# A change to a kernel

A Trainium2 kernel in Tile for eight cores. Each change is traced through the code before it is run; then its result is given, and at the end why.

## The inputs

From the reference program:

~~~python
kernel_name = 'mk_adj_ffn_d1_adj_r2_be54ae'
_drawn_inputs = setup_float32
def setup_float32(seed: int=0):
    np.random.seed(seed)
    _w = jnp.asarray
    def _rec_inputs():
        import jax
        import jax.numpy as jnp
        _gk = jax.random.key(0)
        x = -0.000125 + 0.9999 * jax.random.normal(jax.random.fold_in(_gk, 1), (16, 512, 256), jnp.float32)
        _a = jax.random.bernoulli(jax.random.fold_in(_gk, 2), 0.015625, (512, 512))
        _a = jnp.logical_or(_a, jnp.swapaxes(_a, -1, -2))
        _a = jnp.logical_or(_a, jnp.eye(512, dtype=bool))
        _af = _a.astype(jnp.float32)
        adj = _af
        return (x, adj)
    x, adj = _rec_inputs()
    def _L0_gnn_setup():
        import jax, jax.numpy as jnp
        import numpy as np
        ALPHA = 0.2
        key = jax.random.key(0)
        k0, k1, k2, k3 = jax.random.split(key, 4)
        B, N, C, F = (64, 512, 256, 256)
        x = jax.random.normal(k0, (B, N, C), dtype=jnp.float32)
        W = jax.random.normal(k1, (C, F), dtype=jnp.float32) * (1.414 / np.sqrt(C + F))
        a = jax.random.normal(k2, (2 * F, 1), dtype=jnp.float32) * (1.414 / np.sqrt(2 * F + 1))
        beta = jnp.ones((1,), dtype=jnp.float32)
        mask = (jax.random.uniform(k3, (N, N)) < 0.3).astype(jnp.float32)
        return {'x': x, 'W': W, 'a': a, 'beta': beta, 'mask': mask}
    _L0_gnn_all = _L0_gnn_setup()
    _L0_gnn_in = {k: v for k, v in _L0_gnn_all.items() if k in ('W', 'a', 'beta')}
    del _L0_gnn_all
    def _L0_ffn_setup():
        import jax, jax.numpy as jnp
        import numpy as np
        B, S, D, DFF, E, K = (4, 1024, 256, 512, 8, 2)
        key = jax.random.key(0)
        ks = jax.random.split(key, 5)
        x = jax.random.normal(ks[0], (B, S, D), dtype=jnp.float32)
        Wg = jax.random.normal(ks[1], (D, E), dtype=jnp.float32) * 0.02
        bg = jnp.zeros((E,), dtype=jnp.float32)
        W1 = jax.random.normal(ks[2], (E, D, 2 * DFF), dtype=jnp.float32) * 0.02
        b1 = jnp.zeros((E, 2 * DFF), dtype=jnp.float32)
        W2 = jax.random.normal(ks[3], (E, DFF, D), dtype=jnp.float32) * 0.02
        b2 = jnp.zeros((E, D), dtype=jnp.float32)
        return {'x': x, 'Wg': Wg, 'bg': bg, 'W1': W1, 'b1': b1, 'W2': W2, 'b2': b2}
    _L0_ffn_all = _L0_ffn_setup()
    _L0_ffn_in = {k: v for k, v in _L0_ffn_all.items() if k in ('Wg', 'bg', 'W1', 'b1', 'W2', 'b2')}
    del _L0_ffn_all
    return {'x': x, 'adj': adj, 'L0_gnn_W': _L0_gnn_in['W'], 'L0_gnn_a': _L0_gnn_in['a'], 'L0_gnn_beta': _L0_gnn_in['beta'], 'L0_ffn_Wg': _L0_ffn_in['Wg'], 'L0_ffn_bg': _L0_ffn_in['bg'], 'L0_ffn_W1': _L0_ffn_in['W1'], 'L0_ffn_b1': _L0_ffn_in['b1'], 'L0_ffn_W2': _L0_ffn_in['W2'], 'L0_ffn_b2': _L0_ffn_in['b2']}
def setup_float32(seed=0):
    import zlib
    import numpy as np
    out = dict(_drawn_inputs(seed))
    spreads = {'L0_ffn_bg': (0.0, 0.301), 'L0_ffn_b1': (0.0, 0.8), 'L0_ffn_b2': (0.0, 0.1)}
    factors = {'L0_ffn_W1': 3.885, 'L0_ffn_W2': 3.853}
    for name, (base, spread) in spreads.items():
        noise = np.random.default_rng([zlib.crc32(name.encode()), seed]).standard_normal(out[name].shape)
        drawn = base * np.exp(spread * noise) if base else spread * noise
        out[name] = jnp.asarray(drawn.astype(out[name].dtype))
    for name, factor in factors.items():
        out[name] = (out[name] * factor).astype(out[name].dtype)
    return out
def setup_inputs():
    return {k: jnp.asarray(v).astype(jnp.bfloat16) for k, v in setup_float32(0).items()}
~~~

## The kernel

This version passes the check below. Parts that the changes do not touch are left out, as marked.

~~~python
import concourse.bass as bass
import concourse.tile as tile
from concourse import mybir
from concourse.libnrt import PhysicalAddress, get_dma_mask_from_physical, logical_to_physical_core_id
from concourse.ap import dram_disjoint_views
from concourse.masks import make_identity
F32 = mybir.dt.float32
BF16 = mybir.dt.bfloat16
U32 = mybir.dt.uint32
I32 = mybir.dt.int32
ACT = mybir.ActivationFunctionType
ALU = mybir.AluOpType
ENG = mybir.EngineType
NB, T, P, D, E, DFF = 2, 4, 128, 256, 8, 512
N = T * P
NT = NB * T
CAP = NB * N
# ... lines 18 to 23 stand in the diff
    lg = arm.logical - arm.logical % 8 + rank
    return logical_to_physical_core_id(lg % 128, arm.node_id_4, trn_type="TRN2")
def kernel(tc: tile.TileContext, ins: dict, outs: list) -> None:
    nc = tc.nc
    out = outs[0]
    from contextlib import ExitStack
# ... lines 30 to 35 stand in the diff
        last = {}
        class InOrder:
            def __init__(self, eng):
                self.eng = eng
            def __getattr__(self, name):
                f = getattr(self.eng, name)
                def call(*a, **k):
                    r = f(*a, **k)
                    e_ = r.ins.engine
                    if e_ in last:
                        tc.add_manual_dep(
                            r.ins, last[e_].name,
                            mybir.DependencyInfo(mybir.DependencyClass.NoSync, mybir.DependencyReason.DATA), reason="issue order",
                        )
                    last[e_] = r.ins
                    return r
                return call
        pe, dve, act_, pool = nc.tensor, nc.vector, nc.scalar, nc.gpsimd
        Wt = const.tile([P, 2, D], BF16, name="Wt")
        a_bc = const.tile([P, 2 * D], BF16, name="a_bc")
        adj = const.tile([P, T, N], BF16, name="adj")
        x_nat = [const.tile([P, T, D], BF16, name=f"x{b}") for b in range(NB)]
        nc.scalar.dma_start(out=Wt[:], in_=ins["L0_gnn_W"].rearrange("(k p) f -> p k f", p=P))
        nc.sync.dma_start(out=x_nat[0][:], in_=ins["x"][0].rearrange("(p t) c -> p t c", t=T))
        nc.scalar.dma_start(out=a_bc[:], in_=ins["L0_gnn_a"].rearrange("f o -> (o f)").partition_broadcast(P))
        nc.sync.dma_start(out=x_nat[1][:], in_=ins["x"][1].rearrange("(p t) c -> p t c", t=T))
        nc.sync.dma_start(out=adj[:], in_=ins["adj"].rearrange("(p t) j -> p t j", t=T))
        beta = const.tile([P, 1], BF16, name="beta")
        nc.scalar.dma_start(out=beta[:], in_=ins["L0_gnn_beta"][:].partition_broadcast(P))
        Wg = const.tile([P, 2, E], BF16, name="Wg")
        nc.sync.dma_start(out=Wg[:], in_=ins["L0_ffn_Wg"].rearrange("(k p) e -> p k e", p=P))
        bg = const.tile([P, E], BF16, name="bg")
        nc.sync.dma_start(out=bg[:], in_=ins["L0_ffn_bg"][:].partition_broadcast(P))
        nc.scalar.preload_act_table_set("natural_log_exp_and_others")
        onesf = const.tile([P, P], F32, name="onesf")
        nc.vector.memset(onesf[:], 1.0)
        meanb = const.tile([P, P], BF16, name="meanb")
        nc.vector.memset(meanb[:], 1.0 / D)
        eps = const.tile([P, 1], F32, name="eps")
        nc.vector.memset(eps[:], 1e-5)
        idf = const.tile([P, P], F32, name="idf")
        make_identity(nc, idf[:])
        idb = const.tile([P, P], BF16, name="idb")
        make_identity(nc, idb[:])
        upf = const.tile([P, P], F32, name="upf")
        nc.vector.memset(upf[:], 1.0)
        nc.gpsimd.affine_select(upf[:], upf[:], pattern=[[1, P]], compare_op=ALU.is_ge, fill=0.0, base=-1, channel_multiplier=-1)
        upb = const.tile([P, P], BF16, name="upb")
        onesb = const.tile([P, P], BF16, name="onesb")
        nc.vector.memset(onesb[:], 1.0)
        def iota(shape, name, pattern, cm=0):
            r = const.tile(shape, F32, name=name)
            nc.gpsimd.iota(r[:], pattern=pattern, base=0, channel_multiplier=cm, allow_small_or_imprecise_dtypes=True)
            return r
        iota8 = iota([P, T, E], "iota8", [[0, T], [1, E]])
        base8 = iota([P, T, E], "base8", [[0, T], [CAP, E]])
        iotap = iota([P, 1], "iotap", [[0, 1]], 1)
        jp128 = iota([P, 1], "jp128", [[0, 1]], P)
        step8 = iota([P, E, E], "step8", [[0, E], [P, E]])
        tri8 = const.tile([P, E, E], F32, name="tri8")
        nc.vector.memset(tri8[:], 1.0)
        nc.gpsimd.affine_select(tri8[:], tri8[:], pattern=[[1, E], [-1, E]], compare_op=ALU.is_ge, fill=0.0, base=0, channel_multiplier=0)
        xsd = nc.dram_tensor("xs", [E * CAP, PW // 2], U32)
        y2 = nc.dram_tensor("y2", [2 * CAP, D], BF16)
        xs3 = xsd[:, :]
        def unordered(ins_, group):
            tc.declare_no_dep(ins_.ins, group=group, reason="rows differ")
            tc.add_to_no_dep_group(group, ins_.ins)
            scat[group].append(ins_.ins)
        def after(ins_, ws):
            for w in ws:
# ... lines 107 to 125 stand in the diff
        junk = const.tile([P, D], F32, name="junk")
        for k in range(2):
            dve.tensor_tensor(Wc[:, k, 0:D], Wt[:, k], cm[:, 0:D], op=ALU.subtract)
            for v in range(2):
                dve.tensor_tensor_reduce(
                    out=junk[:], in0=Wc[:, k, 0:D], in1=a_bc[:, v * D : (v + 1) * D], scale=1.0, scalar=0.0,
                    op0=ALU.mult, op1=ALU.add, accum_out=Wc[:, k, D + v : D + v + 1],
                )
        wh = dve.tensor_copy(Whi[:], Wc[:])
        dve.tensor_tensor(Wlo[:], Wc[:], Whi[:], op=ALU.subtract)
        b1r = const.tile([E, 2 * DFF], BF16, name="b1r")
        b2d = const.tile([NT * E, NT, D], BF16, name="b2d")
        nc.gpsimd.memset(b2d[:], 0.0)
        zr = const.tile([P, PW // 2], U32, name="zr")
        nc.vector.memset(zr[:], 0)
        late = [
            nc.sync.dma_start(
                out=xsd.rearrange("(e r) c -> r e c", e=E)[0:P], in_=zr[:].unsqueeze(1).to_broadcast([P, E, PW // 2])
            ),
            nc.sync.dma_start(out=b1r[:], in_=ins["L0_ffn_b1"][:, :]),
        ]
        W1 = const.tile([P, E, 2, 2 * DFF], BF16, name="W1")
        for e in range(E):
            late.append(nc.sync.dma_start(out=W1[:, e], in_=ins["L0_ffn_W1"][e].rearrange("(k p) f -> p k f", p=P)))
        QC = 4 * P
        wcat = nc.dram_tensor("wcat", [E, P, QC + 4 * D], BF16)
        for e in range(E):
            w1e = ins["L0_ffn_W1"][e].rearrange("(k p) (h c) -> k p h c", p=P, h=2)
            for k in range(2):
                late.append(
                    nc.sync.dma_start(
                        out=wcat[e][:, k * 2 * P : (k + 1) * 2 * P].rearrange("p (h c) -> p h c", h=2), in_=w1e[k][:, :, 0:P]
                    )
                )
            late.append(
                nc.sync.dma_start(
                    out=wcat[e][:, QC:].rearrange("p (k f) -> p k f", k=4), in_=ins["L0_ffn_W2"][e].rearrange("(k p) f -> p k f", p=P)
                )
            )
        for t in range(NT):
            late.append(nc.sync.dma_start(out=b2d[t * E : (t + 1) * E, t], in_=ins["L0_ffn_b2"][:, :]))
        for l in late:
            after(l, [wh.ins])
        Wgf = const.tile([P, 2, E], F32, name="Wgf")
        pkall = const.tile([P, 2, NT, PW // 2], U32, name="pkall")
# ... lines 171 to 173 left out
        nc.gpsimd.iota(pkf[:, :, :, D // 2], pattern=[[CAP, 2], [N, NB], [1, T]], base=0, channel_multiplier=T, allow_small_or_imprecise_dtypes=True)
        x1m = const.tile([P, NT, D], F32, name="x1m")
        def rstd_of(mv, G, tag):
            l = small.tile([P, G], F32, name="lnv", tag="lnv" + tag)
            act_.activation(l[:], mv, ACT.Ln, bias=eps[:])
            r = small.tile([P, G], F32, name="rstd", tag="rstd" + tag)
            act_.activation(r[:], l[:], ACT.Exp, scale=-0.5)
            return r
        oha = const.tile([P, 2, NT, E], F32, name="oha")
        pro = {}
        betaf = const.tile([P, 1], F32, name="betaf")
        def gate_prep():
            for k in range(2):
                pe.matmul(cmg, lhsT=meanb[:], rhs=Wg[:, k], start=k == 0, stop=k == 1)
            for k in range(2):
                dve.tensor_tensor(Wgf[:, k], Wg[:, k], cmg, op=ALU.subtract)
# ... lines 190 to 200 left out
        def betas(b):
            dve.tensor_scalar(pro[b]["brs"][:], pro[b]["rstd"][:], betaf[:, 0:1], None, op0=ALU.mult)
        def turn(b):
            xT = work.tile([P, 2, T, P], BF16, name="xT")
            pT = ps.tile([P, 2, T, P], BF16, name="pT", tag="E", bufs=3)
# ... lines 206 to 215 left out
        def project(b, tiles, first, last_):
            q = pro[b]
            if first:
                q["s2b"] = ps.tile([P, T, P], F32, name="s2b", tag="pX")
            dgs = q.setdefault("dgs", [])
            def spread():
                t, dg = dgs.pop(0)
                pe.matmul(q["s2b"][:, t], lhsT=onesf[:], rhs=dg[:], start=True, stop=True)
            for t in tiles:
                ph = ps.tile([P, 512], F32, name="ph", tag="E", bufs=3)
# ... lines 226 to 233 left out
                dve.tensor_scalar(q["s12"][:, t], ph[:, D : D + 2], r_, None, op0=ALU.mult)
                dg = work.tile([P, P], F32, name="dg")
                dve.tensor_scalar(dg[:], idf[:], q["s12"][:, t, 1:2], None, op0=ALU.mult)
                dgs.append((t, dg))
                if b == 0:
                    dve.tensor_scalar(q["hb"][:, t, 0:D], ph[:, 0:D], r_, None, op0=ALU.mult)
                else:
                    act_.activation(q["hb"][:, t, 0:D], ph[:, 0:D], ACT.Copy, scale=r_)
                act_.activation(q["bh"][:, t], ph[:, 0:D], ACT.Copy, scale=q["brs"][:, t : t + 1])
# ... lines 243 to 246 left out
        H = 2
        TH = T // H
        at, ro = {}, {}
        def A1(p):
            b, pr = divmod(p, TH)
            q = pro[b]
            zx = small.tile([P, H], F32, name="zx")
            zs = []
            for i in range(H):
                t = pr * H + i
                u = work.tile([P, T, P], F32, name="u")
                pool.tensor_scalar(u[:], q["s2s"][:], 1.0, q["s12"][:, t, 0:1], op0=ALU.mult, op1=ALU.add)
                z = work.tile([P, T, P], F32, name="z", bufs=6)
                dve.tensor_tensor_reduce(
                    out=z[:], in0=u[:], in1=adj[:, t].rearrange("p (q c) -> p c q", c=T), scale=1.0, scalar=-3.0e38,
                    op0=ALU.mult, op1=ALU.max, accum_out=zx[:, i : i + 1],
                )
                zs.append(z)
            nz = small.tile([P, H], F32, name="nz")
            dve.tensor_scalar(nz[:], zx[:], -1.0, None, op0=ALU.mult)
            ng = small.tile([P, H], F32, name="ng")
            dve.scalar_tensor_tensor(ng[:], in0=nz[:], scalar=0.2, in1=nz[:], op0=ALU.mult, op1=ALU.min)
            at[p] = dict(zs=zs, ng=ng)
        def A2(p):
            q = at[p]
            q["E1"] = work.tile([P, H, T, P], BF16, name="E1", bufs=3)
            q["E2"] = work.tile([P, H, T, P], BF16, name="E2")
            for i in range(H):
                act_.activation(q["E1"][:, i], q["zs"][i][:], ACT.Exp, bias=q["ng"][:, i : i + 1])
                act_.activation(q["E2"][:, i], q["zs"][i][:], ACT.Exp, bias=q["ng"][:, i : i + 1], scale=0.2)
        def A3(p):
            q = at[p]
            E1, E2 = q["E1"], q["E2"]
            q["ET"] = ET = work.tile([P, H, T, P], BF16, name="ET")
            pEs = []
            for i in range(H):
                dve.tensor_tensor(E1[:, i], E1[:, i], E2[:, i], op=ALU.max)
                pE = ps.tile([P, 2 * T, P], BF16, name="pE", tag="E", bufs=3)
                for c in range(T):
                    pe.transpose(pE[:, c], E1[:, i, c], idb[:])
                pEs.append(pE)
            act_.activation(ET[:, 0], pEs[0][:, 0:T], ACT.Copy)
            dve.tensor_copy(ET[:, 1], pEs[1][:, 0:T])
        def A5(p):
            b, pr = divmod(p, TH)
            q, w = pro[b], at[p]
            for i in range(H):
                t = pr * H + i
                pH = ps.tile([P, 512], F32, name="pH", tag="pH", bufs=2)
# ... lines 296 to 299 left out
                dve.scalar_tensor_tensor(
                    q["v"][:, t], in0=pH[:, 0:D], scalar=ri[:], in1=q["bh"][:, t], op0=ALU.mult, op1=ALU.add
                )
        G = H
        def where(p):
            b, pr = divmod(p, TH)
            t0 = pr * H
            return b, slice(t0, t0 + G), b * T + t0, slice(b * T + t0, b * T + t0 + G)
        def R1(p):
            b, ts_, j0, js = where(p)
            v = pro[b]["v"]
            ex = work.tile([P, G, D], F32, name="ex")
            act_.activation(ex[:], v[:, ts_], ACT.Exp)
            r = work.tile([P, G, D], F32, name="r")
            dve.scalar_tensor_tensor(r[:], in0=v[:, ts_], scalar=0.0, in1=x_nat[b][:, ts_], op0=ALU.max, op1=ALU.add)
            ro[p] = dict(ex=ex, r=r)
        def R2(p):
            b, ts_, j0, js = where(p)
            q = ro[p]
            dve.scalar_tensor_tensor(x1m[:, js], in0=q["ex"][:], scalar=1.0, in1=q["r"][:], op0=ALU.min, op1=ALU.add)
            pX = ps.tile([P, G, 2, P], F32, name="pX", tag="pX")
            xf = work.tile([P, G, 2, P], F32, name="xf")
            for t in range(G):
                for k in range(2):
                    pe.transpose(pX[:, t, k], x1m[:, j0 + t, k * P : (k + 1) * P], idf[:])
            mv2 = small.tile([P, G, 2], F32, name="mv2")
            bss = small.tile([P, G, 6], F32, name="bss2")
            for t in range(G):
                dve.bn_stats(out=bss[:, t], in_=x1m[:, j0 + t])
            for t in range(G):
                dve.bn_aggr(out=mv2[:, t], in_=bss[:, t])
            act_.activation(xf[:], pX[:], ACT.Copy)
            q["rstd2"] = rstd2 = rstd_of(mv2[:, :, 1], G, "2")
            nm = small.tile([P, G], F32, name="nm")
            dve.scalar_tensor_tensor(nm[:], in0=mv2[:, :, 0], scalar=-1.0, in1=rstd2[:], op0=ALU.mult, op1=ALU.mult)
            for t in range(G):
                for k in range(2):
                    pe.matmul(plg_all[:, j0 + t], lhsT=xf[:, t, k], rhs=Wgf[:, k], start=k == 0, stop=k == 1)
            for t in range(G):
                act_.activation(
                    pkb[:, 0, j0 + t, 0:D], x1m[:, j0 + t], ACT.Identity, scale=rstd2[:, t : t + 1], bias=nm[:, t : t + 1]
                )
            dve.tensor_copy(pkall[:, 1, js, 0 : D // 2], pkall[:, 0, js, 0 : D // 2])
        def R4(p):
            b, ts_, j0, js = where(p)
            q = ro[p]
            rstd2 = q["rstd2"]
            lg = small.tile([P, G, E], F32, name="lg")
            q["m8"] = m8 = small.tile([P, G, E], F32, name="m8")
            i8 = small.tile([P, G, E], U32, name="i8")
            for t in range(G):
                dve.scalar_tensor_tensor(
                    lg[:, t], in0=plg_all[:, j0 + t], scalar=rstd2[:, t : t + 1], in1=bg[:], op0=ALU.mult, op1=ALU.add
                )
            for t in range(G):
                dve.max(out=m8[:, t], in_=lg[:, t])
            for t in range(G):
                dve.max_index(out=i8[:, t], in_max=m8[:, t], in_values=lg[:, t])
            fi = small.tile([P, G, 2], F32, name="fi")
            dve.tensor_copy(fi[:], i8[:, :, 0:2])
            dm = small.tile([P, G], F32, name="dm")
            dve.tensor_tensor(dm[:], m8[:, :, 1], m8[:, :, 0], op=ALU.subtract)
            q["ed"] = ed = small.tile([P, G], F32, name="ed")
            act_.activation(ed[:], dm[:], ACT.Exp)
            oh = oha[:, :, js]
            dve.tensor_tensor(
                oh, iota8[:, 0:G].unsqueeze(1).to_broadcast([P, 2, G, E]),
                fi[:].rearrange("p g q -> p q g").unsqueeze(3).to_broadcast([P, 2, G, E]), op=ALU.is_equal,
            )
            dve.tensor_tensor(masks[:, js], oh[:, 0], oh[:, 1], op=ALU.add)
            for t in range(G):
                pe.matmul(pR_all[:, j0 + t], lhsT=upb[:], rhs=masks[:, j0 + t], start=True, stop=j0 + t == 0)
                for u_ in range(j0 + t):
                    pe.matmul(pR_all[:, j0 + t], lhsT=onesb[:], rhs=masks[:, u_], start=False, stop=u_ == j0 + t - 1)
        def R6(p):
            b, ts_, j0, js = where(p)
            q = ro[p]
            oh = oha[:, :, js]
            ed = q["ed"]
            wv = [pkf[:, q_, js, D // 2 + 1] for q_ in range(2)]
            e1 = small.tile([P, G], F32, name="e1")
            dve.tensor_scalar(e1[:], ed[:], 1.0, None, op0=ALU.add)
            dve.reciprocal(wv[0], e1[:])
            dve.tensor_tensor(wv[1], wv[0], ed[:], op=ALU.mult)
            pos8 = small.tile([P, G, E], F32, name="pos8")
            dve.tensor_tensor(pos8[:], pR_all[:, js], base8[:, 0:G], op=ALU.add)
            ohp = small.tile([P, 2, G, E], F32, name="ohp")
            dve.tensor_tensor(ohp[:], oh, pos8[:].unsqueeze(1).to_broadcast([P, 2, G, E]), op=ALU.mult)
            posf = small.tile([P, 2, G], F32, name="posf")
            dve.tensor_reduce(posf[:], ohp[:], axis=mybir.AxisListType.X, op=ALU.add)
            posi = small.tile([P, 2, G], U32, name="posi")
            dve.tensor_copy(posi[:], posf[:])
            for t in range(G):
                for q_ in range(2):
                    sc = pool.indirect_dma_start(
                        out=xsd[:, :], out_offset=bass.IndirectOffsetOnAxis(ap=posi[:, q_, t : t + 1], axis=0),
# ... lines 396 to 401 stand in the diff
        betas(0)
        project(0, [0, 1, 2, 3], True, True)
        stats(1)
        betas(1)
        turn(1)
        project(1, [0, 1, 2, 3], True, True)
        gate_prep()
        dve.tensor_copy(upb[:], upf[:])
        A1(0)
        A2(0)
        A1(1)
        A3(0)
# ... lines 414 to 506 stand in the diff
            nc.sync.dma_start(out=wx[:], in_=wcat[bass.ds(ex_, 1), :, :].squeeze(0))
            w1q = wx[:, 0:QC].rearrange("p (k h c) -> p k h c", k=2, h=2)
# ... lines 509 to 520 stand in the diff
            nc.vector.tensor_copy(xgT[:], pG[:, 0:2])
# ... lines 522 to 529 stand in the diff
            sa = mo.tile([P, T, P], BF16, name="sa")
            act = mo.tile([P, T, P], BF16, name="act")
            for h, pp in ((0, pa), (1, pg)):
                for m in range(T):
                    for k in range(2):
                        c0 = h * DFF + m * P
# ... lines 536 to 544 stand in the diff
        w8 = const.tile([P, NT, E], F32, name="w8")
        w8T = const.tile([NT * E, P], BF16, name="w8T")
        def gate_b2():
            nc.vector.tensor_tensor(
                w8p[:], oha[:], pkf[:, :, :, D // 2 + 1].unsqueeze(3).to_broadcast([P, 2, NT, E]), op=ALU.mult
            )
            nc.vector.tensor_tensor(w8[:], w8p[:, 0], w8p[:, 1], op=ALU.add)
            pW = pm.tile([P, 2 * D], F32, name="py")
            tp(pW[0 : NT * E, 0:P], w8[:].rearrange("p t e -> p (t e)"), idf[:])
            nc.vector.tensor_copy(w8T[:], pW[0 : NT * E, 0:P])
        def add_b2(c):
            pb = pm.tile([P, 2 * D], F32, name="py")
            mm(pb[:], lhsT=w8T[:], rhs=b2d[:, 2 * c : 2 * c + 2].rearrange("p t d -> p (t d)"), start=True, stop=True)
            xc = x1m[:, 2 * c : 2 * c + 2].rearrange("p t d -> p (t d)")
            nc.vector.scalar_tensor_tensor(xc, in0=xc, scalar=-1.0, in1=pb[:], op0=ALU.add, op1=ALU.add)
        def down(j):
            w2, act, xm, di = yst[j]
            py = pm.tile([P, 2 * D], F32, name="py")
            for m in range(T):
                mm(py[:, 0:D], lhsT=act[:, m], rhs=w2[:, m], start=m == 0, stop=m == T - 1)
            yb = mo.tile([P, D], BF16, name="yb")
            nc.scalar.activation(yb[:], py[:, 0:D], ACT.Copy, scale=xm[:, 1:2])
            sc = nc.gpsimd.indirect_dma_start(
                out=y2[:, :], out_offset=bass.IndirectOffsetOnAxis(ap=di[:, 0:1], axis=0), in_=yb[:], in_offset=None,
                bounds_check=2 * CAP - 1, oob_is_err=False,
            )
            unordered(sc, "y2")
        pre(0)
        pre(1)
        up(0)
        for j in range(NBLK):
            if j + 2 < NBLK:
                pre(j + 2)
            if j + 1 < NBLK:
                up(j + 1)
            down(j)
            if j == 0:
                gate_b2()
            elif j <= 4:
                add_b2(j - 1)
        NCH = NT // H
        ob = mo.tile([P, NCH, H * D], BF16, name="ob", bufs=1)
        yl = mo.tile([P, NCH, 2, H, D], BF16, name="yl", bufs=1)
        every = mo.tile([P, 8, NCH, H * D], BF16, name="every", bufs=1)
        for c in range(NCH):
            b, h0 = c // TH, c % TH * H
            eng = nc.sync if c % 2 == 0 else nc.scalar
            for q in range(2):
                r0 = q * CAP + b * N
                ld = eng.dma_start(
                    out=yl[:, c, q], in_=y2[r0 : r0 + N, :].rearrange("(p t) c -> p t c", t=T)[:, h0 : h0 + H]
                )
                after(ld, scat["y2"])
            ys = mo.tile([P, H, D], F32, name="ys")
            nc.vector.tensor_tensor(ys[:], x1m[:, c * H : (c + 1) * H], yl[:, c, 0], op=ALU.add)
            nc.vector.tensor_tensor(ob[:, c].rearrange("p (t d) -> p t d", t=H), ys[:], yl[:, c, 1], op=ALU.add)
        with tc.collective(replica_groups=[list(range(8))], shared_outs=[every[:]], sems=NCH) as cc:
            sems = cc.sems
            for arm in tc.SwitchCoreId([ENG.Pool, ENG.SP]):
                rank = arm.logical % 8
                root = PhysicalAddress.from_phys(chip_core(arm, 0))
                if rank == 0:
                    total = 0
                    for r in range(1, 8):
                        total += bin(get_dma_mask_from_physical(chip_core(arm, r), chip_core(arm, 0))).count("1")
                    def rows(c):
                        b, h0 = c // TH, c % TH * H
                        return out.rearrange("(r b) (p t) c -> b p r t c", b=NB, t=T)[b][:, :, h0 : h0 + H]
                    for c in range(NCH):
                        nc.sync.dma_start(out=rows(c)[:, 0], in_=ob[:, c].rearrange("p (t d) -> p t d", t=H))
                    cc.wait_entry_barrier(synchronizes=[every[:]])
                    for c in range(NCH):
                        cc.wait_inc(sems[c], total, acquire=[every[:, :, c]])
                        nc.sync.dma_start(
                            out=rows(c)[:, 1:8].rearrange("p r t d -> p r (t d)"), in_=every[:, 1:8, c]
                        )
                else:
                    for c in range(NCH):
                        cc.remote_dma(
                            out_ap=every[:, rank, c], in_ap=ob[:, c], remote_sem=sems[c],
                            local_sem=None, pid=root.pnc, routing_id=arm.pa.rid,
                            dma_engine_mask=get_dma_mask_from_physical(arm.pa.phys, chip_core(arm, 0)),
                        )
~~~

## The check

Each version is built for the chip and then run in the instruction-level simulator with its race detector on. The run must end, and the outputs must be finite and agree with the reference within bounds. A version can fail by a data race, a semaphore race, a deadlock, NaN or inf, wrong values, a read of memory that it has not written, or a refusal by the build. The simulator fills memory that was never written with NaN and refuses most reads of bytes that still belong to an earlier tile. Tile gives a tile its slot at its first write; tiles of one tag take their slots in the order in which the code first writes them, while other ready work may be reordered; a deadlock over slots is found when the kernel is built.

## Change 1, to the kernel above

~~~diff
--- before.py
+++ after.py
@@ -18,6 +18,8 @@
 NBLK = (2 * CAP + E * (P - 1)) // P
 PW = D + 8
 BIG = 1.0e6
+EARLY = 6
+NA = -(-(2 * EARLY * P - E * (P - 1)) // P)
 def input_shard_spec():
     return {"x": (("core_a", "core_b", "hbm"), None, None)}
 def chip_core(arm, rank):
@@ -30,6 +32,8 @@
     with ExitStack() as st:
         const = st.enter_context(tc.sbuf_pool(name="const", bufs=1))
         small = st.enter_context(tc.sbuf_pool(name="small", bufs=4))
+        psc = st.enter_context(tc.psum_pool(name="psc", bufs=1))
+        mo = st.enter_context(tc.sbuf_pool(name="mo", bufs=3))
         gst = st.enter_context(ExitStack())
         work = gst.enter_context(tc.sbuf_pool(name="work", bufs=2))
         ps = gst.enter_context(tc.psum_pool(name="ps", bufs=1))
@@ -107,19 +111,23 @@
                 tc.add_manual_dep(
                     ins_.ins, w.name, mybir.DependencyInfo(mybir.DependencyClass.Sync, mybir.DependencyReason.DATA), reason="order"
                 )
-        scat = {"xs": [], "y2": []}
+        scat = {"xs": [], "xs_early": [], "y2": []}
         masks = const.tile([P, NT, E], BF16, name="masks")
-        smt = ps.tile([P, 512], F32, name="smt")
-        plg_all = ps.tile([P, 512], F32, name="plgt")[:, 0 : NT * E].rearrange("p (t e) -> p t e", t=NT)
-        pR_all = smt[:, NT * E : 2 * NT * E].rearrange("p (t e) -> p t e", t=NT)
-        pC = smt[:, 2 * NT * E : 2 * NT * E + E]
-        lohi = smt[:, 2 * NT * E + 2 * E : 2 * NT * E + 2 * E + 2 * NBLK].rearrange("p (k j) -> p k j", k=2)
-        cmg = smt[:, 2 * NT * E + E : 2 * NT * E + 2 * E]
-        pb1 = smt[:, 192 : 192 + 2 * T * NBLK].rearrange("p (m j) -> p m j", m=2 * T)
-        poT = smt[0:E, 400 : 400 + NBLK]
+        smt = psc.tile([P, 512], F32, name="smt")
+        pR_all = smt[:, 0 : NT * E].rearrange("p (t e) -> p t e", t=NT)
+        cmg = smt[:, 64 : 64 + E]
+        pCa = smt[:, 72 : 72 + E]
+        pC = smt[:, 80 : 80 + E]
+        NBB = NBLK - NA
+        lohi = smt[:, 88 : 88 + 2 * NBB].rearrange("p (k j) -> p k j", k=2)
+        pb1a = smt[:, 192 : 192 + 2 * T * NA].rearrange("p (m j) -> p m j", m=2 * T)
+        pb1b = smt[:, 256 : 256 + 2 * T * NBB].rearrange("p (m j) -> p m j", m=2 * T)
+        poTa = smt[0:E, 416 : 416 + NA]
+        poTb = smt[0:E, 432 : 432 + NBB]
         cm = ps.tile([P, 512], F32, name="cm", tag="E", bufs=3)
         for k in range(2):
             pe.matmul(cm[:, 0:D], lhsT=meanb[:], rhs=Wt[:, k], start=k == 0, stop=k == 1)
+        plg_all = ps.tile([P, 512], F32, name="plgt")[:, 0 : NT * E].rearrange("p (t e) -> p t e", t=NT)
         Wc = const.tile([P, 2, D + 2], F32, name="Wc")
         Whi = const.tile([P, 2, D + 2], BF16, name="Whi")
         Wlo = const.tile([P, 2, D + 2], BF16, name="Wlo")
@@ -396,6 +404,99 @@
                         in_=pkall[:, q_, j0 + t], in_offset=None,
                     )
                     unordered(sc, "xs")
+                    if j0 + t >= EARLY:
+                        tc.add_to_no_dep_group("xslate", sc.ins)
+                    else:
+                        scat["xs_early"].append(sc.ins)
+        X = mybir.AxisListType.X
+        def col(name, dt=F32, w=1):
+            return const.tile([P, w], dt, name=name)
+        def cumulate(n, tag):
+            t88 = const.tile([P, E, E], F32, name="t88" + tag)
+            cum = col("cum" + tag, w=E)
+            nc.vector.tensor_tensor(t88[:], tri8[:], n.unsqueeze(1).to_broadcast([P, E, E]), op=ALU.mult)
+            nc.vector.tensor_reduce(cum[:], t88[:], axis=X, op=ALU.add)
+            return cum
+        def count_steps(c, tag):
+            t88 = const.tile([P, E, E], F32, name="s88" + tag)
+            n = col("n" + tag, w=E)
+            nc.vector.tensor_tensor(t88[:], c.unsqueeze(2).to_broadcast([P, E, E]), step8[:], op=ALU.is_gt)
+            nc.vector.tensor_reduce(n[:], t88[:], axis=X, op=ALU.add)
+            return n
+        def locate(cum, n, tag):
+            le, lm = col("le" + tag, w=E), col("lm" + tag, w=E)
+            eb, cb = col("eb" + tag), col("cb" + tag)
+            nc.vector.tensor_scalar(le[:], cum[:], iotap[:, 0:1], None, op0=ALU.is_le)
+            nc.vector.tensor_reduce(eb[:], le[:], axis=X, op=ALU.add)
+            nc.vector.tensor_tensor_reduce(
+                out=lm[:], in0=le[:], in1=n[:], scale=1.0, scalar=0.0, op0=ALU.mult, op1=ALU.add, accum_out=cb[:]
+            )
+            return eb, cb
+        def bias1(ecl, nb, poT, pb1, tag):
+            oc = col("oc" + tag, w=E)
+            nc.vector.tensor_scalar(oc[:], iota8[:, 0], ecl[:, 0:1], None, op0=ALU.is_equal)
+            nc.tensor.transpose(poT, oc[0:nb, :], idf[0:nb, 0:nb])
+            oeT = const.tile([E, nb], BF16, name="oeT" + tag)
+            nc.vector.tensor_copy(oeT[:], poT)
+            for m in range(2 * T):
+                nc.tensor.matmul(pb1[:, m], lhsT=b1r[:, m * P : (m + 1) * P], rhs=oeT[:], start=True, stop=True)
+            b1s = const.tile([P, 2 * T, nb], F32, name="b1s" + tag)
+            nc.vector.tensor_copy(b1s[:], pb1)
+            return b1s
+        tabA, tabB = col("tabA", I32, 2), col("tabB", I32, 2)
+        taken = col("taken", w=E)
+        def table_a():
+            for t in range(EARLY):
+                pe.matmul(pCa, lhsT=onesb[:], rhs=masks[:, t], start=t == 0, stop=t == EARLY - 1)
+            cnt = col("cnta", w=E)
+            nc.vector.tensor_scalar(cnt[:], pCa, float(1 - P), None, op0=ALU.add)
+            full = count_steps(cnt, "a")
+            cum = cumulate(full, "a")
+            eb, cb = locate(cum, full, "a")
+            c128 = col("c128a")
+            nc.vector.tensor_copy(tabA[:, 0:1], eb[:])
+            nc.vector.tensor_scalar(c128[:], cb[:], float(-P), jp128[:, 0:1], op0=ALU.mult, op1=ALU.add)
+            nc.vector.scalar_tensor_tensor(tabA[:, 1:2], in0=eb[:], scalar=float(CAP), in1=c128[:], op0=ALU.mult, op1=ALU.add)
+            b1 = bias1(eb, NA, poTa, pb1a, "a")
+            nc.vector.tensor_tensor(taken[:], full[:], cum[:], op=ALU.subtract)
+            nc.vector.tensor_scalar(taken[:], taken[:], float(NA), 0.0, op0=ALU.add, op1=ALU.max)
+            nc.vector.tensor_tensor(taken[:], taken[:], full[:], op=ALU.min)
+            return b1
+        inval = const.tile([P, NBB], F32, name="inval")
+        def table_b():
+            for t in range(NT):
+                pe.matmul(pC, lhsT=onesb[:], rhs=masks[:, t], start=t == 0, stop=t == NT - 1)
+            cnt = col("cntb", w=E)
+            nc.vector.tensor_copy(cnt[:], pC)
+            nblk = count_steps(cnt, "b")
+            nc.vector.tensor_tensor(nblk[:], nblk[:], taken[:], op=ALU.subtract)
+            cum = cumulate(nblk, "b")
+            eb, cb = locate(cum, nblk, "b")
+            oe, lm2 = col("oe", w=E), col("lm2", w=E)
+            nj, tj, c0, c128, st0, st_, ecl = [col(n) for n in ("nj", "tj", "c0", "c128", "st0", "st_", "ecl")]
+            nc.vector.tensor_scalar(ecl[:], eb[:], float(E - 1), None, op0=ALU.min)
+            nc.vector.tensor_copy(tabB[:, 0:1], ecl[:])
+            nc.vector.tensor_scalar(oe[:], iota8[:, 0], eb[:, 0:1], None, op0=ALU.is_equal)
+            for in1, res in ((cnt, nj), (taken, tj)):
+                nc.vector.tensor_tensor_reduce(
+                    out=lm2[:], in0=oe[:], in1=in1[:], scale=1.0, scalar=0.0, op0=ALU.mult, op1=ALU.add, accum_out=res[:]
+                )
+            nc.vector.tensor_tensor(c0[:], tj[:], cb[:], op=ALU.subtract)
+            nc.vector.tensor_scalar(c128[:], c0[:], float(P), jp128[:, 0:1], op0=ALU.mult, op1=ALU.add)
+            nc.vector.scalar_tensor_tensor(st0[:], in0=nj[:], scalar=float(-P), in1=c128[:], op0=ALU.add, op1=ALU.min)
+            nc.vector.tensor_scalar(st_[:], st0[:], 0.0, None, op0=ALU.max)
+            nc.vector.scalar_tensor_tensor(tabB[:, 1:2], in0=ecl[:], scalar=float(CAP), in1=st_[:], op0=ALU.mult, op1=ALU.add)
+            lh = const.tile([NBB, 2, NBB], F32, name="lh")
+            for k, bound in enumerate((c128, nj)):
+                nc.vector.tensor_tensor(bound[:], bound[:], st_[:], op=ALU.subtract)
+                nc.vector.tensor_scalar(lh[:, k], idf[0:NBB, 0:NBB], bound[0:NBB, 0:1], None, op0=ALU.mult)
+            nc.tensor.matmul(lohi, lhsT=onesf[0:NBB, :], rhs=lh[:], start=True, stop=True)
+            v1 = const.tile([P, NBB], F32, name="v1")
+            nc.vector.tensor_scalar(v1[:], lohi[:, 0], iotap[:, 0:1], None, op0=ALU.is_le)
+            nc.vector.tensor_scalar(inval[:], lohi[:, 1], iotap[:, 0:1], None, op0=ALU.is_gt)
+            nc.vector.tensor_tensor(inval[:], inval[:], v1[:], op=ALU.mult)
+            nc.vector.tensor_scalar(inval[:], inval[:], -BIG, BIG, op0=ALU.mult, op1=ALU.add)
+            return bias1(ecl, NBB, poTb, pb1b, "b")
         stats(0)
         turn(0)
         dve.tensor_copy(betaf[:], beta[:])
@@ -414,93 +515,44 @@
         A2(1)
         A5(0)
         A1(2)
+        R1(0)
         A3(1)
         A2(2)
+        R2(0)
         A5(1)
         A1(3)
+        R4(0)
         A3(2)
         A2(3)
+        R6(0)
         A5(2)
-        R1(0)
-        R2(0)
         R1(1)
+        R2(1)
         A3(3)
         A5(3)
-        R4(0)
-        R6(0)
-        R2(1)
+        R4(1)
         R1(2)
-        R4(1)
+        R6(1)
         R2(2)
         R1(3)
-        R6(1)
+        R4(2)
         R2(3)
-        R4(2)
         R6(2)
+        b1a = table_a()
         R4(3)
         R6(3)
-        for t in range(NT):
-            pe.matmul(pC, lhsT=onesb[:], rhs=masks[:, t], start=t == 0, stop=t == NT - 1)
-        cnt = const.tile([P, E], F32, name="cnt")
-        nc.vector.tensor_copy(cnt[:], pC)
-        X = mybir.AxisListType.X
-        t88 = const.tile([P, E, E], F32, name="t88")
-        nblk = const.tile([P, E], F32, name="nblk")
-        nc.vector.tensor_tensor(t88[:], cnt[:].unsqueeze(2).to_broadcast([P, E, E]), step8[:], op=ALU.is_gt)
-        nc.vector.tensor_reduce(nblk[:], t88[:], axis=X, op=ALU.add)
-        cum = const.tile([P, E], F32, name="cum")
-        nc.vector.tensor_tensor(t88[:], tri8[:], nblk[:].unsqueeze(1).to_broadcast([P, E, E]), op=ALU.mult)
-        nc.vector.tensor_reduce(cum[:], t88[:], axis=X, op=ALU.add)
-        def col(name, dt=F32, w=1):
-            return const.tile([P, w], dt, name=name)
-        le, lm, oe = col("le", w=E), col("lm", w=E), col("oe", w=E)
-        eb, cb, nj, c128, st0, st_, ecl = [col(n) for n in ("eb", "cb", "nj", "c128", "st0", "st_", "ecl")]
-        tab = col("tab", I32, 2)
-        nc.vector.tensor_scalar(le[:], cum[:], iotap[:, 0:1], None, op0=ALU.is_le)
-        nc.vector.tensor_reduce(eb[:], le[:], axis=X, op=ALU.add)
-        nc.vector.tensor_scalar(ecl[:], eb[:], float(E - 1), None, op0=ALU.min)
-        nc.vector.tensor_copy(tab[:, 0:1], ecl[:])
-        nc.vector.tensor_tensor_reduce(
-            out=lm[:], in0=le[:], in1=nblk[:], scale=1.0, scalar=0.0, op0=ALU.mult, op1=ALU.add, accum_out=cb[:]
-        )
-        nc.vector.tensor_scalar(oe[:], iota8[:, 0], eb[:, 0:1], None, op0=ALU.is_equal)
-        lm2 = col("lm2", w=E)
-        nc.vector.tensor_tensor_reduce(
-            out=lm2[:], in0=oe[:], in1=cnt[:], scale=1.0, scalar=0.0, op0=ALU.mult, op1=ALU.add, accum_out=nj[:]
-        )
-        nc.vector.tensor_scalar(c128[:], cb[:], float(-P), jp128[:, 0:1], op0=ALU.mult, op1=ALU.add)
-        nc.vector.scalar_tensor_tensor(st0[:], in0=nj[:], scalar=float(-P), in1=c128[:], op0=ALU.add, op1=ALU.min)
-        nc.vector.tensor_scalar(st_[:], st0[:], 0.0, None, op0=ALU.max)
-        nc.vector.scalar_tensor_tensor(tab[:, 1:2], in0=ecl[:], scalar=float(CAP), in1=st_[:], op0=ALU.mult, op1=ALU.add)
-        lh = const.tile([NBLK, 2, NBLK], F32, name="lh")
-        for k, bound in enumerate((c128, nj)):
-            nc.vector.tensor_tensor(bound[:], bound[:], st_[:], op=ALU.subtract)
-            nc.vector.tensor_scalar(lh[:, k], idf[0:NBLK, 0:NBLK], bound[0:NBLK, 0:1], None, op0=ALU.mult)
-        nc.tensor.matmul(lohi, lhsT=onesf[0:NBLK, :], rhs=lh[:], start=True, stop=True)
-        v1 = const.tile([P, NBLK], F32, name="v1")
-        inval = const.tile([P, NBLK], F32, name="inval")
-        nc.vector.tensor_scalar(v1[:], lohi[:, 0], iotap[:, 0:1], None, op0=ALU.is_le)
-        nc.vector.tensor_scalar(inval[:], lohi[:, 1], iotap[:, 0:1], None, op0=ALU.is_gt)
-        nc.vector.tensor_tensor(inval[:], inval[:], v1[:], op=ALU.mult)
-        nc.vector.tensor_scalar(inval[:], inval[:], -BIG, BIG, op0=ALU.mult, op1=ALU.add)
-        oc = col("oc", w=E)
-        nc.vector.tensor_scalar(oc[:], iota8[:, 0], ecl[:, 0:1], None, op0=ALU.is_equal)
-        nc.tensor.transpose(poT, oc[0:NBLK, :], idf[0:NBLK, 0:NBLK])
-        oeT = const.tile([E, NBLK], BF16, name="oeT")
-        nc.vector.tensor_copy(oeT[:], poT)
-        for m in range(2 * T):
-            nc.tensor.matmul(pb1[:, m], lhsT=b1r[:, m * P : (m + 1) * P], rhs=oeT[:], start=True, stop=True)
-        b1s = const.tile([P, 2 * T, NBLK], F32, name="b1s")
-        nc.vector.tensor_copy(b1s[:], pb1)
+        b1b = table_b()
         gst.close()
-        mo = st.enter_context(tc.sbuf_pool(name="mo", bufs=3))
         pm = st.enter_context(tc.psum_pool(name="pm", bufs=2))
         pst, yst = {}, {}
         pq = InOrder(nc.tensor)
         mm, tp = pq.matmul, pq.transpose
+        def slot(j):
+            return (tabA, j, b1a) if j < NA else (tabB, j - NA, b1b)
         def pre(j):
+            tab, jj, _ = slot(j)
             _, (ex_, row) = nc.values_load_multi_w_load_instructions(
-                tab[j : j + 1, 0:2], [ENG.SP], min_val=0, max_val=E * CAP - P, skip_runtime_bounds_check_because="computed within the expert lists"
+                tab[jj : jj + 1, 0:2], [ENG.SP], min_val=0, max_val=E * CAP - P, skip_runtime_bounds_check_because="computed within the expert lists"
             )
             ex_ = nc.s_assert_within(ex_, 0, E - 1, skip_runtime_bounds_check_because="column 0 holds a clamped expert index")
             wx = mo.tile([P, QC + 4 * D], BF16, name="wx", bufs=7)
@@ -509,12 +561,17 @@
             w2 = wx[:, QC:].rearrange("p (k c) -> p k c", k=4)
             xgu = mo.tile([P, PW // 2], U32, name="xg", bufs=10)
             ld = nc.sync.dma_start(out=xgu[:], in_=xs3[bass.ds(row, P), :])
-            after(ld, scat["xs"])
+            if j < NA:
+                tc.declare_no_dep(ld.ins, group="xslate", reason="full blocks hold early tiles only")
+            after(ld, scat["xs_early"] if j < NA else scat["xs"])
             xg = xgu[:].bitcast(BF16)
             xm = xgu[:].bitcast(F32)[:, D // 2 : D // 2 + 2]
             di = small.tile([P, 1], U32, name="di", bufs=10)
-            nc.gpsimd.tensor_scalar(di[:], xm[:, 0:1], inval[:, j : j + 1], 2 * BIG, op0=ALU.max, op1=ALU.min)
-            pG = pm.tile([P, 8, P], BF16, name="pG")
+            if j < NA:
+                nc.gpsimd.tensor_copy(di[:], xm[:, 0:1])
+            else:
+                nc.gpsimd.tensor_scalar(di[:], xm[:, 0:1], inval[:, jj : jj + 1], 2 * BIG, op0=ALU.max, op1=ALU.min)
+            pG = pm.tile([P, 8, P], BF16, name="pG", bufs=1)
             for k in range(2):
                 tp(pG[:, k], xg[:, k * P : (k + 1) * P], idb[:])
             xgT = mo.tile([P, 2, P], BF16, name="xgT")
@@ -522,8 +579,9 @@
             pst[j] = (w1q, w2, xgT, xm, di)
         def up(j):
             w1q, w2, xgT, xm, di = pst[j]
+            tab, jj, b1s = slot(j)
             _, (er,) = nc.values_load_multi_w_load_instructions(
-                tab[j : j + 1, 0:1], [ENG.PE], min_val=0, max_val=E - 1, skip_runtime_bounds_check_because="computed within the expert lists"
+                tab[jj : jj + 1, 0:1], [ENG.PE], min_val=0, max_val=E - 1, skip_runtime_bounds_check_because="computed within the expert lists"
             )
             pa = pm.tile([P, T, P], F32, name="pa")
             pg = pm.tile([P, T, P], F32, name="pg")
@@ -536,9 +594,9 @@
                         w = w1q[:, k, h] if m == 0 else W1[:, bass.ds(er, 1), k, c0 : c0 + P].squeeze(1)
                         mm(pp[:, m], lhsT=w, rhs=xgT[:, k], start=k == 0, stop=k == 1)
             for m in range(T):
-                nc.scalar.activation(sa[:, m], pa[:, m], ACT.Silu, bias=b1s[:, m, j : j + 1])
+                nc.scalar.activation(sa[:, m], pa[:, m], ACT.Silu, bias=b1s[:, m, jj : jj + 1])
                 nc.vector.scalar_tensor_tensor(
-                    act[:, m], in0=pg[:, m], scalar=b1s[:, T + m, j : j + 1], in1=sa[:, m], op0=ALU.add, op1=ALU.mult
+                    act[:, m], in0=pg[:, m], scalar=b1s[:, T + m, jj : jj + 1], in1=sa[:, m], op0=ALU.add, op1=ALU.mult
                 )
             yst[j] = (w2, act, xm, di)
         w8p = const.tile([P, 2, NT, E], F32, name="w8p")
~~~

### Trace

1. The diff, hunk by hunk.
 - Constants: `EARLY = 6` and `NA`.
 - Pools: `psc` (PSUM, one buffer) and `mo` (SBUF) are opened before `gst`, so before `work` and `ps`.
 - `smt` moves from `ps` to `psc` with new column ranges, and `plg_all` is created after `cm`. `scat` gains `xs_early`.
 - `R6`: scatters from tile 6 on join the group `xslate`; the others go on `xs_early`.
 - New functions `table_a` and `table_b` with their const tiles. They replace the single table.
 - The order of the A/R calls changes. `b1a = table_a()` comes before `R4(3)`, and the old `mo` line after `gst.close()` is removed.
 - `pre` and `up` select a table by `slot(j)`. Loads for `j < NA` wait on early scatters only, and `pG` drops to one buffer.

2. Constants. CAP is 2·512 = 1024. NBLK = (2048 + 8·127)//128 = 3064//128 = 23. NA = ceil((1536 − 1016)/128) = ceil(520/128) = 5, so NBB = 18.

3. Columns of `smt`, in fp32:
 - pR 0–63, cmg 64–71, pCa 72–79, pC 80–87, lohi 88–123.
 - pb1a 192–231, pb1b 256–399, poTa 416–420, poTb 432–449.

 Nothing overlaps and all of it lies below 512.

4. PSUM banks.
 - While `ps` is open: tag E 3, pX 1, pH 2, plgt 1, plus smt 1, which is 8.
 - After `gst.close()`: smt 1, pG 1, pa 2, pg 2, py 2, which is 8.

 Both phases fit. With `pG` still at two buffers the second would have been 9, so `bufs=1` closes it.

5. Do five full blocks exist? `count_steps` on `cnt - 127` counts k with cnt − 127 > 128k, which is floor(cnt/128). Six tiles give 1536 entries, and at most 127 per expert are lost, so 520/128 rounds up to 5 full blocks. First trip, j = 0: `cb` is the number of full blocks of earlier experts, and c128 = (0 − cb)·128 + 0. Last trip, j = 4, still lies below the total of `cum`, so `eb` ≤ 7. Rows of `tabA` past 4 are never loaded.

6. Table B. `taken = full - cum + NA`, clamped to 0 and full, is the share of each expert in the first five blocks. Then `nblk - taken` is cumulated, and `c0 = tj - cb` with `jp128` gives (taken + j − start)·128. At most 23 − 5 = 18 blocks remain, which is NBB. For an empty block `nj` is 0, so the upper bound is 0 and every row becomes BIG. A partial block starts at nj − 128, and rows already handled are masked through `c128`. The values close.

7. Could a late scatter write rows that an early load reads? Ranks come from `upb` within a tile plus `onesb` over all earlier tiles, so a row below the early count belongs to tiles 0–5. `table_a` counts `masks[:, t]` for t in 0..5. R6(0), R6(1) and R6(2) handle tiles 0–1, 2–3 and 4–5 and fill `xs_early`; tiles 6 and 7 carry `xslate`. The rows are disjoint, and `after(ld, scat["xs_early"] ...)` orders the needed scatters.

8. Accumulation in the shared bank. `pCa` is a six-matmul group in the bank of `pR_all`. By the Trainium skill's PSUM page, a first matmul clears the written bits of its whole bank on the quadrants it writes. As written, `pCa` starts and ends between R4(2) and R4(3), so no pR group is open across it. The printed lines do not show whether the tensor instructions here are wrapped in `InOrder`; this suspicion stays minor.

9. Operands. `nc.gpsimd.tensor_copy(di[:], xm[:, 0:1])` reads and writes SBUF, so GpSimd is allowed. The table reads of `pCa`, `pC`, `lohi` and `pb1` are on the vector engine, one PSUM tensor each.

10. The move of `mo`. Before, `work` was closed by `gst.close()` and only then was `mo` opened, so they could use the same bytes. Now `mo` is open beneath `work`. Does the sum still fit? `mo`, bytes per partition:
 - wx 1536·2·7 = 21504; xg 544·10 = 5440; xgT 512·3 = 1536.
 - sa and act 1024·3 each = 6144; yb 512·3 = 1536.
 - ob 4·512·2 = 4096; yl 4·2·2·256·2 = 8192.
 - `every` 8·4·512·2 = 32768; ys 2048·3 = 6144.

 The total is 87360.

11. `work`, from the printed tiles: xT 4096, dg 1024, u 4096, z 2048·6 = 12288, E1 2048·3 = 6144, E2 4096, ET 4096, ex 4096, r 4096, xf 4096. The total is 48128.

12. `const`, with small tiles padded to 32 bytes:
 - Wt, a_bc, adj, x_nat: 10240. From beta to tri8: 3520, so 13760. masks: 13888.
 - Wc, Whi, Wlo: 4192, so 18080. junk 1024, b1r 2048, b2d 4096, zr 544: 25792.
 - W1 8·2·1024·2 = 32768: 58560. Wgf 64, pkall 2·8·132·4 = 8448, x1m 8192, oha 512, betaf 32: 75808.
 - The two tables about 3100, and w8p, w8, w8T 1024: about 79900.

13. Sum: 87360 + 48128 + 79900 = 215388 bytes. By the Trainium skill's SBUF page, a partition has 224 KiB, of which about 208 KiB (212992 bytes) is usable after the descriptor scratch. The printed tiles of three pools already exceed this by about 2.4 KB, with `small` not counted.

14. That is within 5 KiB, so what remains is added. `small` has about thirty tags, at 32 bytes or more with four buffers, so roughly 4–6 KB. The allocations of `s2s`, `hb`, `bh` and `v` are left out, but they are used for both batches: `s2s` feeds a [P, T, P] operand, and `hb`, `bh`, `v` each hold T·D values. At two bytes or more per value, that is at least about 12–16 KB. The total comes to about 230–240 KB, beyond 212992 and probably beyond the full 229376.

15. Would the version before fit by the same count? There `mo` replaced `work`: about 79900 + 87360 + 6000 + 16000 = 189 KB, below 212992. With `work` in place of `mo` it was smaller still. So the count agrees with the passing code.

16. Could the tiles of `mo` still share bytes with `work`? Every `mo` tile is first written after `gst.close()` in code order, but the pool itself is now open across the whole life of `work`. Sharing would need space handed out per tag rather than per open pool. The `gst` stack, closed before the later pools are opened, points to space held per open pool. Nothing printed settles this, and it is the main uncertainty.

17. Weighing. The table arithmetic, the row disjointness and the PSUM banks close. The SBUF sum does not: `mo` at 87360 bytes, with `every` at 32768 of it, now stands beside `work` and `const`. This would be met at build time, before any simulated instruction, and would hold on every schedule. The forecast is a build refusal for lack of SBUF space; the possible bank interleaving in step 8 ranks far behind.

Verdict before the run: the build refuses it (chance of passing: 32 in 100).

### Result

The version was refused by the build.

~~~text
ValueError: Not enough space for pool "work" with 71.0625 kb per partition, max_allocated=0 in MemoryType.SB. There was 39.625 kb per partition left
Pool allocated at kernel.py:49
~~~

## Trying a fix

Steps 10 to 13 and 17 already found this: `mo`, opened before `gst`, stands beside `work`. The message gives 71.0625 KB needed and 39.625 KB left, so 31.4375 KB are missing. `ob`, `yl` and `every`, used only at the end, hold 4 + 8 + 32 = 44 KB of it.

~~~diff
--- before.py
+++ after.py
@@ -544,4 +544,5 @@
         b1b = table_b()
         gst.close()
+        fin = st.enter_context(tc.sbuf_pool(name="fin", bufs=1))
         pm = st.enter_context(tc.psum_pool(name="pm", bufs=2))
         pst, yst = {}, {}
@@ -642,7 +643,7 @@
                 add_b2(j - 1)
         NCH = NT // H
-        ob = mo.tile([P, NCH, H * D], BF16, name="ob", bufs=1)
-        yl = mo.tile([P, NCH, 2, H, D], BF16, name="yl", bufs=1)
-        every = mo.tile([P, 8, NCH, H * D], BF16, name="every", bufs=1)
+        ob = fin.tile([P, NCH, H * D], BF16, name="ob", bufs=1)
+        yl = fin.tile([P, NCH, 2, H, D], BF16, name="yl", bufs=1)
+        every = fin.tile([P, 8, NCH, H * D], BF16, name="every", bufs=1)
         for c in range(NCH):
             b, h0 = c // TH, c % TH * H
~~~

Without the 44 KB, 83.625 KB are left for `work`, which needs 71.0625. After `gst.close()` its space serves `fin`, and the block tiles of `mo` keep their own bytes for early loads. The refusal hid all later checks. The main risk is the shared bank of `smt`: a matmul of `bias1` with `start=True` writes the bank of the `pR_all` groups. The `xslate` exemption is a smaller one. Chance of passing: 64 in 100.

The patched version passed the check.

The build now accepts the pools and the patched version passed the simulator's checks; it was not run on a chip. The patch cures the fault: `ob`, `yl` and `every` no longer stand beside `work`. The early tables and the block tiles' own space stay. It gives up separate bytes for those three tiles. `ys` is another tail tile that could move. The feared interleaving in the bank of `smt` raised no failure in this run.

## Why change 1 failed

The message bears out the rule that space is held per open pool; the roughly 208 KiB per partition is the SBUF page's figure. In the passing kernel `mo` was opened after `gst.close()`, so it could take the bytes of `work`. A tile's late first write does not help when its pool is already open: the refusal comes at the pool.

On a chip. The build refuses this version, so no program exists and nothing reaches a chip.

The trace in hindsight. The forecast was right. Step 13 decided it, with the printed tiles of three pools about 2.4 KB over about 208 KiB.

Step 8 is false: "The printed lines do not show whether the tensor instructions here are wrapped in `InOrder`". They show `pe, dve, act_, pool = nc.tensor, nc.vector, nc.scalar, nc.gpsimd`, unwrapped. The patched version keeps that `pCa` arrangement and passed.

Step 14 put the left-out tiles at 12–16 KB at least, and `work` at 72768 bytes exceeds the printed 48128 by 24640. Its total of about 230–240 KB is therefore low: with about 212800 bytes as the limit, less 40576 and plus 72768, the message gives about 245000. Step 15 used the same 16000 bytes, without printed lines that place them beside `mo`; its conclusion, that the version before fits, stands because that version passed. Step 6 says that a partial block starts at nj − 128; where `nj` is below 128 the maximum with 0 in `st_` makes it start at 0, which leaves its conclusion as it is. The message settles step 16's doubt: `mo` holds its space while `work` is opened.

To carry over. When a change opens a pool earlier so that it is live together with one it used to follow, add up both pools in bytes, and check which of its tiles are needed only after the other closes.
